# A change to a kernel

A Trainium2 kernel in raw Bass. Each change is traced through the code before it is run; then its result is given, and at the end why.

## The inputs

From the reference program:

~~~python
kernel_name = 'mk_gnn_resnorm_d1_gnn_r8_8d9e11'
_drawn_inputs = setup_inputs
def setup_inputs(seed: int=0):
    np.random.seed(seed)
    _w = jnp.asarray
    def _rec_inputs():
        import jax
        import jax.numpy as jnp
        _gk = jax.random.key(seed)
        x = -0.000202 + 1 * jax.random.normal(jax.random.fold_in(_gk, 1), (6250, 256), jnp.float32)
        src = jax.random.randint(jax.random.fold_in(_gk, 2), (200000,), 0, 6250, jnp.int32)
        dst = jax.random.randint(jax.random.fold_in(_gk, 3), (200000,), 0, 6250, jnp.int32)
        _o = jnp.argsort(dst, stable=True)
        src = src[_o]
        dst = dst[_o]
        return (x, src, dst)
    x, src, dst = _rec_inputs()
    def _L0_gnn_setup():
        import jax, jax.numpy as jnp
        import numpy as np
        N_NODES = 3125
        N_EDGES = 50000
        D = 256
        key = jax.random.key(seed)
        k1, k2, k3, k4, k5 = jax.random.split(key, 5)
        feat = jax.random.normal(k1, (N_NODES, D), dtype=jnp.float32)
        src = jax.random.randint(k2, (N_EDGES,), 0, N_NODES, dtype=jnp.int32)
        dst = jax.random.randint(k3, (N_EDGES,), 0, N_NODES, dtype=jnp.int32)
        a = float(np.sqrt(6.0 / (D + D)))
        W1 = jax.random.uniform(k4, (D, D), minval=-a, maxval=a, dtype=jnp.float32)
        W2 = jax.random.uniform(k5, (D, D), minval=-a, maxval=a, dtype=jnp.float32)
        b = jnp.zeros((D,), dtype=jnp.float32)
        return {'feat': feat, 'W1': W1, 'W2': W2, 'b': b, 'src': src, 'dst': dst}
    _L0_gnn_all = _L0_gnn_setup()
    _L0_gnn_in = {k: v for k, v in _L0_gnn_all.items() if k in ('W1', 'W2', 'b')}
    del _L0_gnn_all
    return {'x': x, 'src': src, 'dst': dst, 'L0_gnn_W1': _L0_gnn_in['W1'], 'L0_gnn_W2': _L0_gnn_in['W2'], 'L0_gnn_b': _L0_gnn_in['b']}
def setup_inputs(seed=0):
    import zlib
    import numpy as np
    out = dict(_drawn_inputs(seed))
    spreads = {'L0_gnn_b': (0.0, 0.8)}
    factors = {'L0_gnn_W2': 5.306}
    for name, (base, spread) in spreads.items():
        noise = np.random.default_rng([zlib.crc32(name.encode()), seed]).standard_normal(out[name].shape)
        drawn = base * np.exp(spread * noise) if base else spread * noise
        out[name] = jnp.asarray(drawn.astype(out[name].dtype))
    for name, factor in factors.items():
        out[name] = (out[name] * factor).astype(out[name].dtype)
    return out
~~~

## The kernel

This version passes the check below. Parts that the changes do not touch are left out, as marked.

~~~python
from contextlib import ExitStack
import concourse.bass as bass
from concourse import mybir
F32 = mybir.dt.float32
F32R = mybir.dt.float32r
BF16 = mybir.dt.bfloat16
I32 = mybir.dt.int32
F16 = mybir.dt.float16
ALU = mybir.AluOpType
ACT = mybir.ActivationFunctionType
AX_X = mybir.AxisListType.X
P = 128
TILES = 8
UNIT = 2
RING = 7
QUARTERS = 4
W = 48
NEAR = 3
LAG = 2
GATHER_BLOCKS = 16
FIRST_SLOT = 17
SLOTS_A_GROUP = (79, 10)
LIST_N = 2
LISTS_W = 4
LIST_STEP = 32
# ... lines 26 to 41 stand in the diff
HOT_RING = 3
PAIR_RING = 4
SPAN = 7
BATCH = 4
SLOTS = 8
def build(nc, x, src, dst, w1, w2, bias, src_t, dst_t, starts, spans, out):
    N, D = x.shape
    E = src.shape[0]
    H = D // P
    BLOCKS = -(-N // P)
    BG = GATHER_BLOCKS
    BD = BLOCKS - BG
    ROWS_LAST = N - (BLOCKS - 1) * P
    HIST_GROUPS = -(-E // (P * HT))
    GROUPS = BG * QUARTERS + 1
    TT = HIST_GROUPS * HT
    GT = -(-(GROUPS + 1) // QUARTERS) * QUARTERS * TILES
    WN = LISTS_W * LIST_N
    WT = LISTS_W
    WB = P // WN
    HT2 = HOT_WINDOWS * WT
    BATCHES = BD * WB // HOT_WINDOWS
    LISTS_B = WB * WT
    SETS = -(-BLOCKS * LISTS_B // P)
    GSETS = BG * LISTS_B // P
    DSETS = SETS - GSETS
    ND0 = BG * P
    LKEYS = LIST_N * BLOCKS
    KEYS = LISTS_W * LKEYS
    TAB = DSETS * P
# ... lines 72 to 81 left out
    with ctx:
        def sb(name, shape, dt):
            return ctx.enter_context(nc.sbuf_tensor(name, shape, dt))
        def sem(name):
# ... lines 86 to 91 stand in the diff
        iota_bps = iota_w[:, P // 2:P].bitcast(BF16)
        w1_sb = sb("w1_sb", [P, H, D], F32)
        w2_sb = sb("w2_sb", [P, H, D], F32)
        bias_sb = sb("bias_sb", [P, D], F32)
# ... lines 96 to 106 stand in the diff
        s_basep = sem("s_basep"); s_setup = sem("s_setup"); s_bcast = sem("s_bcast")
        s_widx = sem("s_widx"); s_wrow = [sem(f"s_wrow{i}") for i in range(SETS)]; s_wkey = sem("s_wkey"); s_lowbits = sem("s_lowbits"); s_lowf = sem("s_lowf")
        s_wtr = sem("s_wtr"); s_wtc = sem("s_wtc"); s_hot1 = sem("s_hot1")
# ... lines 110 to 112 left out
        s_ya = sem("s_ya"); s_p0 = sem("s_p0"); s_r = sem("s_r"); s_p1 = sem("s_p1"); s_p2 = sem("s_p2")
        s_high = sem("s_high")
# ... lines 115 to 121 stand in the diff
            return tables.enter_context(nc.sbuf_tensor(name, shape, dt))
        words = sbt("words", [P, SETS * 2 * P], I32)
        wbits = sbt("wbits", [P, 2, DSETS, P], I32)
# ... lines 125 to 132 left out
        in_set = sbt("in_set", [P, ROW_CHUNKS, SETS], BF16)
        before_set = sbt("before_set", [P, ROW_CHUNKS, SETS], BF16)
        tables.close()
# ... lines 136 to 145 stand in the diff
                return ph1.enter_context(nc.sbuf_tensor(name, shape, dt))
# ... lines 147 to 157 stand in the diff
            held_i = sb1("held_i", [1, GT // TILES], I32)
            held = sb1("held", [1, GT // TILES], F32)
            near = sb1("near", [1, GT // TILES], F32)
            in_reach = sb1("in_reach", [1, GROUPS], F32)
            widx = sb1("widx", [P, SETS], I32)
            hist = ExitStack()
            def sbh(name, shape, dt):
# ... lines 165 to 171 stand in the diff
            iota_i = sbh("iota_i", [P, P], I32)
            start_i = sbh("start_i", [P, P], I32)
            start_h = sbh("start_h", [P, P], F16)
# ... lines 175 to 180 stand in the diff
            lo_step = sbh("lo_step", [P, 2, HT, P], BF16)
            hi_hot1 = sbh("hi_hot1", [P, HI_RING, HT, HI_COLS], BF16)
# ... lines 183 to 186 left out
            def ps1(name, shape):
                return ph1.enter_context(nc.psum_tensor(name, shape, F32))
            base_ps = ps1("base_ps", [P, 512])
# ... lines 190 to 196 stand in the diff
            stepped = sorted(signed + pooled)
            list_batches = ([(k, s, min(4, SETS - s)) for s in range(GSETS, SETS, 4) for k in range(2)]
                            + [(0, s, min(4, GSETS - s)) for s in range(0, GSETS, 4)])
# ... lines 200 to 202 left out
            with nc.Block() as block:
                @block.sync
                def _(sp):
                    sp.dma_start(starts_i[:, :], starts[:, :]).then_inc(s_starts, 16)
                    sp.dma_start(src_i[:, :], src_t[:, :]).then_inc(s_src, 16)
                    sp.dma_start(dst_f[:, :], dst_t[:, 0:GT]).then_inc(s_dst, 16)
                    sp.dma_start(xs[:, 0:BLOCKS - 1, :],
                                 x[0:(BLOCKS - 1) * P, :].rearrange("(c p) d -> p c d", p=P)).then_inc(s_x, 16)
                    sp.wait_ge(s_pad, 1)
                    sp.dma_start(xs[0:ROWS_LAST, BLOCKS - 1, :], x[(BLOCKS - 1) * P:N, :]).then_inc(s_x, 16)
# ... lines 213 to 222 left out
                def _(pool):
# ... lines 224 to 226 left out
                    nc.gpsimd.iota(held_i[0:1, :], pattern=[[P, GT // TILES // QUARTERS], [0, QUARTERS]], base=-LAG * P,
                                   channel_multiplier=0)
# ... lines 229 to 232 left out
                    nc.gpsimd.memset(xs[:, BLOCKS - 1, :], 0.0)
# ... lines 234 to 239 stand in the diff
                    pool.wait_ge(s_widx, 1)
                    nc.gpsimd.nop(nofuse=True)
                    for s in range(SETS):
                        nc.gpsimd.indirect_dma_start(
                            out=words[:, s * 2 * P:(s + 1) * 2 * P], out_offset=None, in_=spans[:, :],
# ... lines 245 to 250 stand in the diff
                        pool.wait_ge(s_differ, at + 1)
                    pool.wait_ge(s_iotab, 1)
                    for i, g in enumerate(pooled):
                        pool.wait_ge(s_pairs1, 2 * (sum(g * HT >= t1 for _, t1 in PAIR_PARTS) + 1))
# ... lines 255 to 263 left out
                def _(dve):
                    n = [0]
                    def link(ins):
                        n[0] += 1
                        ins.then_inc(s_setup, 1)
                        dve.wait_ge(s_setup, n[0])
# ... lines 270 to 281 left out
                    for c0, c1 in BELOW_PARTS:
                        nc.vector.tensor_tensor(starts_below[:, c0:c1, :],
                                                start_h[:, :].unsqueeze(1).to_broadcast([P, c1 - c0, P]),
                                                row_h[:, 1, c0:c1].unsqueeze(2).to_broadcast([P, c1 - c0, P]),
                                                ALU.is_gt).then_inc(s_below, 1)
                    dve.wait_ge(s_src, 16)
                    for t0, t1 in PAIR_PARTS:
                        nc.vector.tensor_single_scalar(bits[:, 0, t0:t1], src_i[:, t0:t1], P - 1, ALU.bitwise_and)
                        nc.vector.tensor_single_scalar(bits[:, 1, t0:t1], src_i[:, t0:t1], 7,
                                                       ALU.arith_shift_right).then_inc(s_bits, 1)
                    nc.vector.tensor_scalar(iota_half[:, :], iota_i[:, :], 0.5, None, ALU.add)
                    nc.vector.tensor_copy(iota_b[:, :], iota_i[:, :]).then_inc(s_iotab, 1)
                    dve.wait_ge(s_iotab, 1)
# ... lines 295 to 301 stand in the diff
                                            ).then_inc(s_widx, 1)
                    def factor_hots(g):
                        part = sum(g * HT >= t1 for _, t1 in PAIR_PARTS)
                        dve.wait_ge(s_pairs1, 2 * (part + 1))
                        at = slice(g * HT, (g + 1) * HT)
# ... lines 307 to 323 left out
                    def gather_tables():
# ... lines 325 to 329 left out
                        for k in range(2):
                            nc.vector.tensor_tensor(rel[:, :, k].rearrange("p (g t) -> p g t", t=TILES),
                                                    dst_f[:, :].rearrange("p (g t) -> p g t", t=TILES),
                                                    base_ps[:, 0:GT // TILES].unsqueeze(2)
                                                    .to_broadcast([P, GT // TILES, TILES]), ALU.subtract)
# ... lines 335 to 386 stand in the diff
                    link(nc.vector.reciprocal(rs[:, :], rtmp[:, :]))
                    link(nc.vector.tensor_tensor(rtmp[:, :], rs[:, :], rs[:, :], ALU.mult))
# ... lines 389 to 391 left out
                    nc.vector.tensor_tensor(rs[:, :], rs[:, :], rtmp[:, :], ALU.mult).then_inc(s_rs, 1)
# ... lines 393 to 400 stand in the diff
                        dve.wait_ge(s_high, c + 1)
                        nc.vector.tensor_tensor(yp[:, b0:b1, D:HALVES * D], xs[:, b0:b1, :],
                                                yp[:, b0:b1, 0:D].bitcast(F32), ALU.subtract)
                    def remainder(c):
# ... lines 405 to 408 left out
                        nc.vector.tensor_tensor(rest[:, c % 2, 0:b1 - b0, :], xs[:, b0:b1, :],
                                                stage[:, c % STAGE, 0:b1 - b0, 0:D], ALU.subtract).then_inc(s_r, 1)
                    def last_part(c):
                        b0, b1 = X_CHUNKS[c]
# ... lines 413 to 440 stand in the diff
                        act.wait_ge(s_bits, i + 1)
# ... lines 442 to 449 left out
                    def steps(i):
# ... lines 451 to 456 left out
                        else:
# ... lines 458 to 460 left out
                            for t in range(HT):
                                last = nc.scalar.activation(lo_step[:, k % 2, t, :], iota_b[:, :], ACT.Sign,
                                                            bias=half_lo[:, g * HT + t:g * HT + t + 1])
                        last.then_inc(s_step, 1)
                    def list_table(b):
                        k, s, m = list_batches[b]
                        act.wait_ge(s_wtr, b + 1)
                        into = tab[:, k, (s - GSETS) * P:(s - GSETS + m) * P] if s >= GSETS else tab_g[:, s * P:(s + m) * P]
                        nc.scalar.copy(into, wt_ps[:, b % 2, 0:m * P]).then_inc(s_wtc, 1)
                    for i in range(len(stepped)):
                        if i == kept_by[0] - 1:
                            act.wait_ge(s_lowbits, 1)
                            nc.scalar.copy(wkey[:, GSETS:, 0, :], wbits[:, 0, :, :]).then_inc(s_lowf, 1)
                        for b in range(len(list_batches)):
# ... lines 475 to 480 stand in the diff
                    nc.scalar.activation(rtmp[:, :], deg[:, :], ACT.Sqrt).then_inc(s_sqrt, 1)
# ... lines 482 to 507 left out
                def _(pe):
# ... lines 509 to 523 left out
                    def histogram(g):
                        pe.wait_ge(s_hot1, g + 1)
                        if g in stepped:
                            pe.wait_ge(s_step, stepped.index(g) + 1)
                            into, low = step_ps, (lo_hotp[:, pooled.index(g) % G_RING, :, :] if g in pooled
                                                  else lo_step[:, signed.index(g) % 2, :, :])
                        else:
                            into, low = hist_ps, lo_hot1[:, plain.index(g) % 2, :, :]
# ... lines 532 to 534 left out
                        last.then_inc(s_hist, 1)
# ... lines 536 to 549 stand in the diff
                            turn_lists(turn_at[g])
# ... lines 551 to 553 left out
                    pe.wait_ge(s_stepsum, 1)
# ... lines 555 to 569 stand in the diff
                return ph2.enter_context(nc.sbuf_tensor(name, shape, dt))
# ... lines 571 to 586 stand in the diff
            stats = sb2("stats", [P, 2, 6], F32)
            mv = sb2("mv", [P, 2, 2], F32)
# ... lines 589 to 598 left out
            emb_ps = ps2("emb_ps", [P, 512])
# ... lines 600 to 612 left out
            s_g0 = sem("s_g0")
# ... lines 614 to 619 stand in the diff
            CW = H * W
            UNITS = TILES // UNIT
            SPLIT = [BLOCKS * i // WB for i in range(WB + 1)]
            DENSE = 1
# ... lines 624 to 627 left out
            ACC_AFTER = 3
# ... lines 629 to 635 left out
            def gathered_from(b):
                at = group_slot(last_group(b + LAG)) + ACC_AFTER
# ... lines 638 to 652 left out
            ends = sorted([((d + 2) * WB, DENSE, d) for d in range(BD)] + [(gathered_from(b), 0, b) for b in range(BG)])
# ... lines 654 to 656 left out
            end_of = {(k, b): n for n, (_, k, b) in enumerate(ends)}
            def ends_due(u, after):
                return [end_at[u - after]] if u - after in end_at else []
# ... lines 660 to 665 stand in the diff
                @block.sync
                def _(sp):
                    def load(n):
                        at, m = node_block(n) * P, rows_in(n)
                        sp.dma_start(xb[0:m, n % 2, :], x[at:at + m, :]).then_inc(s_xb[n % 2], 16)
                    load(0)
                    load(1)
                    for n in range(len(ends)):
                        at, m = node_block(n) * P, rows_in(n)
                        sp.wait_ge(s_o, n + 1)
                        sp.dma_start(out[at:at + m, :], emb[0:m, n % 2, :]).then_inc(s_out[n % 2], 16)
                        if n + 2 < len(ends):
                            load(n + 2)
                    for k in range(2):
                        sp.wait_ge(s_out[k], 16 * len(range(k, len(ends), 2)))
                @block.gpsimd
                def _(pool):
# ... lines 683 to 700 left out
                def _(act):
# ... lines 702 to 718 left out
                    def block_sums(b):
                        j = b + LAG
                        act.wait_ge(s_near, j)
                        if b >= 1:
                            act.wait_ge(s_g0, b)
                        nc.scalar.copy(gb[:, :, :], gT[:, (j % 2) * H:(j % 2) * H + H, 0:P]).then_inc(s_gb, 1)
                    def low_sums(n):
                        _, _, b = ends[n]
                        at = node_block(n)
# ... lines 728 to 730 left out
                        nc.scalar.activation(low_sum[:, :], g_ps[:, b % 2, D:HALVES * D], ACT.Copy,
                                             scale=rs[:, at:at + 1]).then_inc(s_lowsum, 1)
                    def copy_uvT(n):
                        act.wait_ge(s_uvT, n + 1)
                        if n >= 1:
                            act.wait_ge(s_prod, n)
                        nc.scalar.copy(uvT[:, :, :], uvT_ps[:, :].rearrange("p (h n) -> p h n", n=P)
                                       ).then_inc(s_uvc, 1)
# ... lines 739 to 745 stand in the diff
                    def row_std(n):
# ... lines 747 to 770 left out
                def _(pe):
# ... lines 772 to 815 left out
                    def turn_sums(b):
                        pe.wait_ge(s_gb, b + 1)
                        if b >= 1:
                            pe.wait_ge(s_uv, end_of[0, b - 1] + 1)
                        pe.wait_ge(s_acc, sum(slot <= gathered_at[b] for slot in slots))
                        for h in range(H):
                            last = nc.tensor.transpose(grp_ps[:, GAT + h * P:GAT + (h + 1) * P], gb[:, h, :], ident[:, :])
                        last.then_inc(s_g0, 1)
# ... lines 824 to 832 left out
                    def weights(n):
# ... lines 834 to 839 stand in the diff
                                                        start=(i == 0 and h == 0), stop=(i == 1 and h == H - 1))
                        last.then_inc(s_prod, 1)
# ... lines 842 to 857 left out
                def _(dve):
# ... lines 859 to 867 left out
                    def accumulate(g):
# ... lines 869 to 871 left out
                        base = nc.vector.value_load(base_i[0:1, g:g + 1], min_val=0, max_val=NEAR * P)
# ... lines 873 to 877 left out
                        at = gT[:, (j % 2) * H:(j % 2) * H + H, bass.ds(base, W)]
                        nc.vector.tensor_tensor(at, at, grp_ps[:, 0:CW].rearrange("p (h w) -> p h w", h=H),
                                                ALU.add).then_inc(s_acc, 1)
# ... lines 881 to 888 left out
                    def place_hots(Q, k):
                        dve.wait_ge(s_pairs, Q + 1)
# ... lines 891 to 897 stand in the diff
                        if k == 1:
                            last.then_inc(s_lo, 1)
                    links = [0]
                    def link(ins):
                        links[0] += 1
                        ins.then_inc(s_v, 1)
                        dve.wait_ge(s_v, links[0])
                    def sums(n):
                        _, k, b = ends[n]
                        e, at = n % 2, node_block(n)
                        if k == DENSE:
                            dve.wait_ge(s_lowsum, b + 1)
                        else:
                            dve.wait_ge(s_g0, b + 1)
# ... lines 912 to 917 stand in the diff
                                                           op0=ALU.mult, op1=ALU.add).then_inc(s_whole, 1)
                            dve.wait_ge(s_whole, b + 1)
                            nc.vector.tensor_tensor(uv[:, 0, :], uv[:, 1, :], xb[:, e, :], ALU.add)
                            nc.vector.tensor_tensor(uv[:, 1, :], uv[:, 1, :], xb[:, e, :], ALU.mult).then_inc(s_uv, 1)
                        else:
                            g_in = grp_ps[:, GAT:GAT + D]
                            nc.vector.scalar_tensor_tensor(out=uv[:, 0, :], in0=g_in, scalar=rs[:, at:at + 1],
# ... lines 925 to 933 stand in the diff
                                                            in1=bias_sb[:, :], op0=ALU.mult, op1=ALU.add))
                        nc.vector.scalar_tensor_tensor(out=emb[:, e, :], in0=emb[:, e, :], scalar=0.01,
                                                       in1=emb[:, e, :], op0=ALU.mult, op1=ALU.max).then_inc(s_emb, 1)
                    def residual(n):
# ... lines 938 to 946 left out
                        nc.vector.tensor_scalar(veps[:, e:e + 1], mv[:, e, 1:2], 1e-5, None, ALU.add).then_inc(s_var, 1)
                    def layer_norm(n):
# ... lines 949 to 951 left out
                        nc.vector.tensor_scalar(emb[:, e, :], emb[:, e, :], mv[:, e, 0:1], rstd[:, e:e + 1],
                                                ALU.subtract, ALU.mult).then_inc(s_o, 1)
# ... lines 954 to 956 left out
                    for u in range(ALL):
# ... lines 958 to 962 left out
                        if u in hot_at:
# ... lines 964 to 969 stand in the diff
                            if g % QUARTERS == 0:
# ... lines 971 to 981 left out
        with ph3:
# ... lines 983 to 1044 left out
            with nc.Block() as block:
# ... lines 1046 to 1150 left out
                def _(dve):
                    with when_general(nc.vector):
# ... lines 1153 to 1159 left out
                        def link(ins, n, at):
                            ins.then_inc(q_v, 1)
                            dve.wait_ge(q_v, n * LINKS3 + at)
# ... lines 1163 to 1202 left out
                        nc.vector.sem_inc(q_emb, 1)
# ... lines 1204 to 1210 left out
def kernel(**inputs):
# ... lines 1212 to 1221 left out
    edges = {k: _np.asarray(inputs[k]) for k in ('src', 'dst')}
    E = edges['src'].shape[0]
    rows = -(-E // LIST_STEP)
# ... lines 1225 to 1231 stand in the diff
                    ('dst_t', padded['dst'].reshape(tiles, P).T.astype(_np.float32)),
                    ('starts', starts), ('spans', spans)):
# ... lines 1234 to 1241 left out
~~~

## The check

Each version is built for the chip and then run in the instruction-level simulator with its race detector on. The run must end, and the outputs must be finite and agree with the reference within bounds. A version can fail by a data race, a semaphore race, a deadlock, NaN or inf, wrong values, a read of memory that it has not written, or a refusal by the build. The simulator fills memory that was never written with NaN and refuses most reads of bytes that still belong to an earlier tile. The race detector takes semaphore waits and drains, with what follows from them, as order. Queue order serves between TensorE's matmuls and transposes, except in the row-tile case below; on another engine it does not order a compute instruction's write after an earlier compute instruction's read, whatever the distance. It also counts as data races, when nothing orders them, two engines on one PSUM bank and 32-partition quadrant, reads included; two matmuls from different row tiles of one tiling mode into one bank and quadrant; and two Pool instructions in which different Q7 cores both read or both write the same 16 partitions, the cores being counted from each operand's start partition. A wait on an engine's compute instruction covers its earlier compute instructions. Most reads of SBUF or PSUM bytes last written under another tensor's name are refused, padding included.

## Change 1, to the kernel above

~~~diff
--- before.py
+++ after.py
@@ -26,16 +26,16 @@
 PAD_ID = 8191
 PARTS = 3
 HALVES = 2
-X_CHUNKS = ((0, 4), (4, 11), (11, 18), (18, 25), (25, 32), (32, 39), (39, 45), (45, 49))
+X_CHUNKS = ((0, 2), (2, 8), (8, 14), (14, 20), (20, 26), (26, 32), (32, 38), (38, 44), (44, 49))
 STAGE = 3
 HT = 16
 HI_COLS = 50
 HI_RING = 6
 G_RING = 3
 FIRST_TURNS = 'VVVSVVVSVVS' * 2
-LATER_TURNS = 'VGVSVGVVGVSGVVGV'
+LATER_TURNS = 'VGVGVVGVSVGVGVGV'
 TABLES_AT = 8
-KEYS_AT = 16
+KEYS_AT = 22
 TURN_STEP = 2
 LAST_SOONER = 3
 HOT_WINDOWS = 2
@@ -86,6 +86,8 @@
             return ctx.enter_context(nc.semaphore(name))
         ident = sb("ident", [P, P], F32)
         ones_b = sb("ones_b", [P, 1], BF16)
+        minus_b = sb("minus_b", [P, 1], BF16)
+        ones_f = sb("ones_f", [P, 1], F32)
         numbers = ExitStack()
         iota_w = numbers.enter_context(nc.psum_tensor("iota_w", [P, 512], F32))
         iota_ps = iota_w[:, 0:P // 2].bitcast(F16)
@@ -96,11 +98,15 @@
         idx_tab = sb("idx_tab", [P, GT], I32)
         rel = sb("rel", [P, GT, 2], F16)
         base_i = sb("base_i", [1, GT // TILES], I32)
-        tab = sb("tab", [P, 2, TAB], F16)
+        tab = sb("tab", [P, 2, TAB], BF16)
+        tab_g = sb("tab_g", [P, GSETS * P], BF16)
+        steps_at = sb("steps_at", [P, 2, LIST_N], BF16)
         rs = sb("rs", [P, BLOCKS], F32)
         has = sb("has", [P, BLOCKS], F32)
         general = sb("general", [1, 1], I32)
         reached = sb("reached", [1, 1], F32)
+        met = sb("met", [P, 2], F32)
+        degrees = sb("degrees", [P, BLOCKS], F32)
         s_iota = sem("s_iota"); s_pad = sem("s_pad"); s_const = sem("s_const"); s_w = sem("s_w")
         s_starts = sem("s_starts"); s_src = sem("s_src"); s_dst = sem("s_dst")
         s_x = sem("s_x")
@@ -115,7 +121,7 @@
         s_differ = sem("s_differ"); s_bits = sem("s_bits"); s_pairs1 = sem("s_pairs1"); s_half = sem("s_half")
         s_step = sem("s_step"); s_steps = sem("s_steps"); s_stepsum = sem("s_stepsum")
         s_below = sem("s_below")
-        s_mask = sem("s_mask"); s_masks = sem("s_masks"); s_indeg = sem("s_indeg"); s_insum = sem("s_insum"); s_inall = sem("s_inall"); s_flag = sem("s_flag")
+        s_limits = sem("s_limits"); s_tables = sem("s_tables"); s_square = sem("s_square"); s_met = sem("s_met")
         s_ystore = [sem(f"s_ystore{i}") for i in range(STAGE)]
         tables = ExitStack()
         def sbt(name, shape, dt):
@@ -136,10 +142,6 @@
         yp = sb("yp", [P, BLOCKS, HALVES * D], F32R)
         wedge = words[:, :].rearrange("p (s k e) -> p s k e", k=2, s=SETS)
         wkey = words[:, :].bitcast(F32).rearrange("p (s k e) -> p s k e", k=2, s=SETS)
-        MASKS = LIST_N * SETS * P // 2
-        masks = words[:, 0:MASKS].bitcast(BF16).rearrange("p (l i) -> p l i", i=LIST_N)
-        mine, met = (words[:, MASKS + i * GT:MASKS + i * GT + GROUPS * TILES].bitcast(F32) for i in range(2))
-        assert MASKS + 2 * GT <= SETS * 2 * P
         ph1 = ExitStack()
         with ph1:
             def sb1(name, shape, dt):
@@ -147,11 +149,9 @@
             xs = sb1("xs", [P, BLOCKS, D], F32)
             deg = sb1("deg", [P, BLOCKS], F32)
             rtmp = sb1("rtmp", [P, BLOCKS], F32)
-            degrees = sb1("degrees", [P, BLOCKS], F32)
-            met_sum = sb1("met_sum", [P, 1], F32)
-            in_sums = sb1("in_sums", [P, 2], F32)
-            in_edges = sb1("in_edges", [P, 1], F32)
-            ones_f = sb1("ones_f", [P, 1], F32)
+            limits = sb1("limits", [P, 3], F32)
+            offset = sb1("offset", [P, GROUPS * TILES], F32)
+            side = sb1("side", [P, GROUPS * TILES], BF16)
             ones = sb1("ones", [1, P], F32)
             thr_i = sb1("thr_i", [P, SETS], I32)
             thr = sb1("thr", [P, SETS], F32)
@@ -165,7 +165,6 @@
                 return hist.enter_context(nc.sbuf_tensor(name, shape, dt))
             dst_f = sbh("dst_f", [P, GT], F32)
             starts_i = sbh("starts_i", [P, ROW_CHUNKS], I32)
-            tab_g = sbh("tab_g", [P, GSETS * P], F16)
             iota_b = sbh("iota_b", [P, P], BF16)
             iota_h = sbh("iota_h", [P, P], F16)
             iota_half = sbh("iota_half", [P, P], BF16)
@@ -175,6 +174,7 @@
             ones_w = sbh("ones_w", [P, P], BF16)
             zeros_b = sbh("zeros_b", [P, P], BF16)
             differ = sbh("differ", [P, P], F32)
+            ident_b = sbh("ident_b", [P, P], F32)
             step_sums = sbh("step_sums", [P, BLOCKS], F32)
             lo_hot1 = sbh("lo_hot1", [P, 2, HT, P], BF16)
             lo_hotp = sbh("lo_hotp", [P, G_RING, HT, P], BF16)
@@ -190,7 +190,6 @@
             hist_ps = ps1("hist_ps", [P, 512])
             below_ps = ps1("below_ps", [P, 512])
             step_ps = ps1("step_ps", [P, 512])
-            in_ps = ps1("in_ps", [P, 512])
             wt_ps = ps1("wt_ps", [P, 2, 512])
             turns = (FIRST_TURNS + LATER_TURNS * HIST_GROUPS)[:HIST_GROUPS]
             signed, pooled, plain = ([g for g in range(HIST_GROUPS) if turns[g] == of] for of in 'SGV')
@@ -234,6 +233,8 @@
                     nc.gpsimd.memset(ident[:, :], 0.0)
                     nc.gpsimd.memset(ones_b[:, :], 1.0)
                     nc.gpsimd.memset(ones_f[:, :], 1.0)
+                    nc.gpsimd.memset(minus_b[:, :], -1.0)
+                    nc.gpsimd.memset(ident_b[:, :], 0.0)
                     nc.gpsimd.memset(differ[:, :], 0.0)
                     nc.gpsimd.drain().then_inc(s_pad, 1)
                     pool.wait_ge(s_pad, 1)
@@ -245,6 +246,15 @@
                             in_offset=bass.IndirectOffsetOnAxis(ap=widx[:, s:s + 1], axis=0)).then_inc(s_wrow[s], 16)
                     nc.gpsimd.affine_select(out=ident[:, :], in_=ident[:, :], compare_op=ALU.not_equal, fill=1.0,
                                             base=0, pattern=[[-1, P]], channel_multiplier=1).then_inc(s_const, 1)
+                    nc.gpsimd.affine_select(out=ident_b[:, :], in_=ident_b[:, :], compare_op=ALU.not_equal,
+                                            fill=float(BLOCKS), base=0, pattern=[[-1, P]], channel_multiplier=1
+                                            ).then_inc(s_const, 1)
+                    for i in range(2):
+                        for k in range(LIST_N):
+                            nc.gpsimd.memset(steps_at[:, i, k:k + 1], float((i + k) * BLOCKS))
+                    for i, limit in enumerate((-(W - 1) / 2, (W / 2) ** 2, ND0 - 0.5)):
+                        last = nc.gpsimd.memset(limits[:, i:i + 1], limit)
+                    last.then_inc(s_limits, 1)
                     for at, (base, fill) in enumerate(((0, 0.5), (1, -0.5), (-(P - 1), 0.5))):
                         nc.gpsimd.affine_select(out=differ[:, :], in_=differ[:, :], compare_op=ALU.not_equal, fill=fill,
                                                 base=base, pattern=[[-1, P]], channel_multiplier=1).then_inc(s_differ, 1)
@@ -295,7 +305,7 @@
                     nc.vector.tensor_copy(iota_w[:, 0:P // 2], iota_h[:, :].bitcast(F32))
                     nc.vector.tensor_copy(iota_w[:, P // 2:P], iota_b[:, :].bitcast(F32)).then_inc(s_iotap, 1)
                     dve.wait_ge(s_iotap, 1)
-                    nc.vector.tensor_copy(thr[:, :], thr_i[:, :])
+                    nc.vector.tensor_scalar(thr[:, :], thr_i[:, :], -1.0, None, ALU.mult)
                     link(nc.vector.tensor_copy(held[0:1, :], held_i[0:1, :]))
                     dve.wait_ge(s_bcast, 1)
                     nc.vector.tensor_scalar(widx[:, :], below_ps[:, 0:SETS], -1.0, 0.0, ALU.add, ALU.max
@@ -335,52 +345,23 @@
                         link(nc.vector.tensor_scalar(in_reach[:, :], near[0:1, 0:GROUPS], float(P), float(NEAR * P),
                                                      ALU.max, ALU.min))
                         link(nc.vector.tensor_tensor(in_reach[:, :], in_reach[:, :], near[0:1, 0:GROUPS], ALU.is_equal))
-                        link(nc.vector.reduce_sum(reached[0:1, :], in_reach[:, :], axis=AX_X))
+                        nc.vector.reduce_sum(reached[0:1, :], in_reach[:, :], axis=AX_X).then_inc(s_tables, 1)
                     def list_keys():
                         for i in range(SETS):
                             dve.wait_ge(s_wrow[i], 16)
-                        nc.vector.tensor_single_scalar(wbits[:, 0, :, :], wedge[:, GSETS:, 0, :], P - 1, ALU.bitwise_and)
-                        nc.vector.tensor_single_scalar(wbits[:, 1, :, :], wedge[:, GSETS:, 0, :], 7, ALU.arith_shift_right)
-                        link(nc.vector.tensor_tensor(wkey[:, :, 1, :], wedge[:, :, 1, :],
-                                                     thr[:, :].unsqueeze(2).to_broadcast([P, SETS, P]), ALU.subtract))
-                        nc.vector.sem_inc(s_lowbits, 1)
-                        link(nc.vector.tensor_scalar(wkey[:, :, 1, :], wkey[:, :, 1, :], -1.0, float(LIST_N),
-                                                     ALU.max, ALU.min))
+                        nc.vector.tensor_single_scalar(wbits[:, 0, :, :], wedge[:, GSETS:, 0, :], P - 1, ALU.bitwise_and
+                                                       ).then_inc(s_lowbits, 1)
+                        link(nc.vector.tensor_single_scalar(wbits[:, 1, :, :], wedge[:, GSETS:, 0, :], 7,
+                                                            ALU.arith_shift_right))
                         nc.vector.scalar_tensor_tensor(out=wkey[:, GSETS:, 1, :], in0=wkey[:, GSETS:, 1, :],
                                                        scalar=float(BLOCKS), in1=wbits[:, 1, :, :],
                                                        op0=ALU.mult, op1=ALU.add).then_inc(s_wkey, 1)
-                    def list_masks():
-                        dve.wait_ge(s_wtc, len(list_batches))
-                        for at, keys, step in ((slice(0, GSETS * P), tab_g[:, :], 1.0),
-                                               (slice(GSETS * P, SETS * P), tab[:, 0, :], float(BLOCKS))):
-                            nc.vector.tensor_single_scalar(masks[:, at, 1], keys, step, ALU.is_ge).then_inc(s_mask, 1)
-                        for i, (at, keys, step) in enumerate(((slice(0, GSETS * P), tab_g[:, :], 1.0),
-                                                              (slice(GSETS * P, SETS * P), tab[:, 0, :], float(BLOCKS)))):
-                            dve.wait_ge(s_mask, i + 1)
-                            nc.vector.scalar_tensor_tensor(out=masks[:, at, 0], in0=keys, scalar=0.0, in1=masks[:, at, 1],
-                                                           op0=ALU.is_ge, op1=ALU.subtract).then_inc(s_mask, 1)
-                        for i, (at, keys, step) in enumerate(((slice(0, GSETS * P), tab_g[:, :], 1.0),
-                                                              (slice(GSETS * P, SETS * P), tab[:, 0, :], float(BLOCKS)))):
-                            dve.wait_ge(s_mask, i + 3)
-                            last = nc.vector.scalar_tensor_tensor(out=masks[:, at, 1], in0=keys, scalar=LIST_N * step,
-                                                                  in1=masks[:, at, 1], op0=ALU.is_lt, op1=ALU.mult)
-                        last.then_inc(s_masks, 1)
-                    def edges_met():
-                        dve.wait_ge(s_masks, 1)
-                        link(nc.vector.tensor_single_scalar(mine[:, :], dst_f[:, 0:GROUPS * TILES], float(ND0), ALU.is_lt))
-                        link(nc.vector.scalar_tensor_tensor(out=met[:, :], in0=rel[:, 0:GROUPS * TILES, 0], scalar=0.0,
-                                                            in1=mine[:, :], op0=ALU.is_ge, op1=ALU.mult))
-                        link(nc.vector.scalar_tensor_tensor(out=mine[:, :], in0=rel[:, 0:GROUPS * TILES, 0],
-                                                            scalar=float(W), in1=met[:, :], op0=ALU.is_lt, op1=ALU.mult))
-                        link(nc.vector.reduce_sum(met_sum[:, :], mine[:, :], axis=AX_X))
                     for g in range(HIST_GROUPS):
                         if g == TABLES_AT:
                             gather_tables()
                         if g == KEYS_AT:
                             list_keys()
                         factor_hots(g)
-                    list_masks()
-                    edges_met()
                     dve.wait_ge(s_histall, 1)
                     nc.vector.tensor_scalar(deg[:, :], hist_ps[:, 0:BLOCKS], 1.0, None, ALU.max).then_inc(s_deg, 1)
                     dve.wait_ge(s_sqrt, 1)
@@ -393,8 +374,6 @@
                     dve.wait_ge(s_rs, 1)
                     def high_half(c):
                         b0, b1 = X_CHUNKS[c]
-                        if c == 0:
-                            dve.wait_ge(s_indeg, 1)
                         nc.vector.tensor_copy(yp[:, b0:b1, 0:D], xs[:, b0:b1, :]).then_inc(s_high, 1)
                     def low_half(c):
                         b0, b1 = X_CHUNKS[c]
@@ -413,28 +392,13 @@
                         dve.wait_ge(s_p1, c + 1)
                         nc.vector.tensor_tensor(stage[:, c % STAGE, 0:b1 - b0, 2 * D:3 * D], rest[:, c % 2, 0:b1 - b0, :],
                                                 stage[:, c % STAGE, 0:b1 - b0, D:2 * D], ALU.subtract).then_inc(s_p2, 1)
-                    def in_degrees():
-                        dve.wait_ge(s_indeg, 1)
-                        nc.vector.tensor_copy(degrees[:, :], in_ps[:, 0:BLOCKS])
-                        link(nc.vector.tensor_scalar(has[:, :], in_ps[:, 0:BLOCKS], 0.0, None, ALU.is_gt))
-                        nc.vector.reduce_sum(in_sums[:, 0:1], degrees[:, :], axis=AX_X)
-                        link(nc.vector.reduce_sum(in_sums[:, 1:2], degrees[:, BG:], axis=AX_X))
-                        link(nc.vector.tensor_tensor(in_sums[:, 0:1], in_sums[:, 0:1], in_sums[:, 1:2], ALU.add))
-                        nc.vector.tensor_tensor(in_edges[:, :], in_sums[:, 0:1], met_sum[:, :], ALU.add).then_inc(s_insum, 1)
-                    def flag():
-                        dve.wait_ge(s_inall, 1)
-                        nc.vector.tensor_scalar(general[0:1, :], in_ps[0:1, P:P + 1], reached[0:1, 0:1],
-                                                float(2 * E + GROUPS), ALU.add, ALU.not_equal).then_inc(s_flag, 1)
                     for c in range(CHUNKS):
                         remainder(c)
                         high_half(c)
                         if c >= 1:
                             last_part(c - 1)
                         low_half(c)
-                        if c == 4:
-                            in_degrees()
                     last_part(CHUNKS - 1)
-                    flag()
                 @block.scalar
                 def _(act):
                     for i, (t0, t1) in enumerate(PAIR_PARTS):
@@ -475,6 +439,16 @@
                             if kept_by[b] == i:
                                 list_table(b)
                         steps(i)
+                    act.wait_ge(s_tables, 1)
+                    act.wait_ge(s_limits, 1)
+                    nc.scalar.activation(offset[:, :], rel[:, 0:GROUPS * TILES, 0], ACT.Square, bias=limits[:, 0:1]
+                                         ).then_inc(s_square, 1)
+                    nc.scalar.activation(side[:, :], dst_f[:, 0:GROUPS * TILES], ACT.Sign, scale=-1.0,
+                                         bias=limits[:, 2:3], accum_out=met[:, 0:1]).then_inc(s_met, 1)
+                    act.wait_ge(s_square, 1)
+                    act.wait_ge(s_met, 1)
+                    nc.scalar.activation(side[:, :], offset[:, :], ACT.Sign, scale=-1.0, bias=limits[:, 1:2],
+                                         accum_out=met[:, 1:2]).then_inc(s_met, 1)
                     act.wait_ge(s_steps, 1)
                     nc.scalar.copy(step_sums[:, :], step_ps[:, 0:BLOCKS]).then_inc(s_stepsum, 1)
                     act.wait_ge(s_deg, 1)
@@ -536,14 +510,20 @@
                     def turn_lists(b):
                         k, s, m = list_batches[b]
                         if b == 0:
-                            pe.wait_ge(s_const, 1)
+                            pe.wait_ge(s_const, 2)
                             pe.wait_ge(s_wkey, 1)
                             pe.wait_ge(s_lowf, 1)
                         if b >= 2:
                             pe.wait_ge(s_wtc, b - 1)
                         for i in range(m):
-                            last = nc.tensor.transpose(wt_ps[:, b % 2, i * P:(i + 1) * P],
-                                                       wkey[:, s + i, 1 - k, :], ident[:, :])
+                            into = wt_ps[:, b % 2, i * P:(i + 1) * P]
+                            if k == 1:
+                                last = nc.tensor.transpose(into, wkey[:, s + i, 0, :], ident[:, :])
+                            else:
+                                nc.tensor.matmul(into, wkey[:, s + i, 1, :], ident[:, :] if s >= GSETS else ident_b[:, :],
+                                                 start=True, stop=False)
+                                last = nc.tensor.matmul(into, thr[:, s + i:s + i + 1].to_broadcast([P, P]), ident_b[:, :],
+                                                        start=False, stop=True)
                         last.then_inc(s_wtr, 1)
                     for g in range(HIST_GROUPS):
                         if g in turn_at:
@@ -555,15 +535,6 @@
                     pe.wait_ge(s_differ, 3)
                     nc.tensor.matmul(hist_ps[:, 0:BLOCKS], differ[:, :], step_sums[:, :],
                                      start=False, stop=True).then_inc(s_histall, 1)
-                    pe.wait_ge(s_masks, 1)
-                    for b in range(BLOCKS):
-                        last = nc.tensor.matmul(in_ps[:, b:b + 1],
-                                                masks[:, b * LISTS_B:(b + 1) * LISTS_B, :].rearrange("p l i -> p (l i)"),
-                                                ones_b[:, :], start=True, stop=True)
-                    last.then_inc(s_indeg, 1)
-                    pe.wait_ge(s_insum, 1)
-                    nc.tensor.matmul(in_ps[0:1, P:P + 1], in_edges[:, :], ones_f[:, :],
-                                     start=True, stop=True).then_inc(s_inall, 1)
         ph2 = ExitStack()
         with ph2:
             def sb2(name, shape, dt):
@@ -571,16 +542,19 @@
             def ps2(name, shape, dt=F32):
                 return ph2.enter_context(nc.psum_tensor(name, shape, dt))
             hot = sb2("hot", [P, 2, TILES, W], BF16)
-            pairs = sb2("pairs", [P, PAIR_RING, 2, HT2, 2], F16)
-            lo_hot = sb2("lo_hot", [P, HOT_RING, HT2, P], F16)
-            key_hot = sb2("key_hot", [P, HOT_RING, HT2, LKEYS], F16)
+            pairs = sb2("pairs", [P, PAIR_RING, 2, HT2, 2], BF16)
+            lo_hot = sb2("lo_hot", [P, HOT_RING, HT2, P], BF16)
+            key_hot = sb2("key_hot", [P, HOT_RING, HT2, LKEYS], BF16)
+            masks = sb2("masks", [P, 2, 2, LISTS_B, LIST_N], BF16)
+            tally = sb2("tally", [P, 3], F32)
+            edges = sb2("edges", [P, 1], F32)
             gb = sb2("gb", [P, H, P], F32)
             xb = sb2("xb", [P, 2, D], F32)
             low_sum = sb2("low_sum", [P, D], F32)
             uv = sb2("uv", [P, 2, D], F32)
             uvT = sb2("uvT", [P, 2 * H, P], F32)
             emb = sb2("emb", [P, 2, D], F32)
-            squares = sb2("squares", [P, D], BF16)
+            squares = uv[:, 0, 0:D // 2].bitcast(BF16)
             ss = sb2("ss", [P, 2], F32)
             nrm = sb2("nrm", [P, 2], F32)
             inv = sb2("inv", [P, 2], F32)
@@ -614,6 +588,7 @@
             s_uv = sem("s_uv"); s_uvT = sem("s_uvT"); s_uvc = sem("s_uvc"); s_prod = sem("s_prod")
             s_emb = sem("s_emb"); s_sq = sem("s_sq"); s_norm = sem("s_norm"); s_v = sem("s_v")
             s_var = sem("s_var"); s_std = sem("s_std"); s_o = sem("s_o")
+            s_mask = sem("s_mask"); s_tally = sem("s_tally"); s_flag = sem("s_flag")
             s_xb = [sem("s_xb0"), sem("s_xb1")]
             s_out = [sem("s_out0"), sem("s_out1")]
             GAT = 192
@@ -660,6 +635,11 @@
             def node_block(n):
                 _, k, b = ends[n]
                 return b + BG if k == DENSE else b
+            couples = sorted((end_of[k, b], k, tuple(range(b, min(b + 2, count))))
+                             for k, count in ((0, BG), (DENSE, BD)) for b in range(0, count, 2))
+            assert all(at >= i for i, (at, _, _) in enumerate(couples))
+            TALLY = len(couples)
+            FLAG = TALLY + 1
             def rows_in(n):
                 return ROWS_LAST if node_block(n) == BLOCKS - 1 else P
             with nc.Block() as block:
@@ -739,7 +719,7 @@
                     def row_norm(n):
                         e = n % 2
                         act.wait_ge(s_emb, n + 1)
-                        nc.scalar.activation(squares[:, :], emb[:, e, :], ACT.Square, accum_out=ss[:, e:e + 1]
+                        nc.scalar.activation(squares, emb[:, e, :], ACT.Square, accum_out=ss[:, e:e + 1]
                                              ).then_inc(s_sq, 1)
                         act.wait_ge(s_sq, n + 1)
                         nc.scalar.activation(nrm[:, e:e + 1], ss[:, e:e + 1], ACT.Sqrt).then_inc(s_norm, 1)
@@ -834,6 +814,16 @@
                         pe.wait_ge(s_uvc, n + 1)
                         if n >= 1:
                             pe.wait_ge(s_emb, n)
+                        if n < TALLY:
+                            pe.wait_ge(s_mask, n + 1)
+                            for j, _ in enumerate(couples[n][2]):
+                                for i, sign in enumerate((ones_b, minus_b)):
+                                    nc.tensor.matmul(emb_ps[:, D + j:D + j + 1],
+                                                     masks[:, j, i, :, :].rearrange("p l k -> p (l k)"), sign[:, :],
+                                                     start=(i == 0), stop=(i == 1))
+                        if n == FLAG:
+                            pe.wait_ge(s_tally, 1)
+                            nc.tensor.matmul(emb_ps[0:1, D:D + 1], edges[:, :], ones_f[:, :], start=True, stop=True)
                         for i, w in enumerate((w1_sb, w2_sb)):
                             for h in range(H):
                                 last = nc.tensor.matmul(emb_ps[:, 0:D], uvT[:, i * H + h, :], w[:, h, :],
@@ -891,7 +881,7 @@
                         cols, hots = ((LKEYS, key_hot), (P, lo_hot))[k]
                         last = nc.vector.tensor_tensor(
                             hots[:, Q % HOT_RING, :, :].rearrange("p t (c two) -> p t c two", two=2),
-                            iota_ps[:, 0:cols].rearrange("p (c two) -> p c two", two=2).unsqueeze(1)
+                            iota_bps[:, 0:cols].rearrange("p (c two) -> p c two", two=2).unsqueeze(1)
                             .to_broadcast([P, HT2, cols // 2, 2]),
                             pairs[:, Q % PAIR_RING, k, :, :].unsqueeze(2).to_broadcast([P, HT2, cols // 2, 2]),
                             ALU.is_equal)
@@ -912,6 +902,7 @@
                         dve.wait_ge(s_xb[e], (n // 2 + 1) * 16)
                         if n >= 1:
                             dve.wait_ge(s_uvT, n)
+                            dve.wait_ge(s_sq, n)
                         if k == DENSE:
                             nc.vector.scalar_tensor_tensor(out=uv[:, 1, :], in0=g_ps[:, b % 2, 0:D],
                                                            scalar=rs[:, at:at + 1], in1=low_sum[:, :],
@@ -925,9 +916,38 @@
                                                            in1=xb[:, e, :], op0=ALU.mult, op1=ALU.add)
                             nc.vector.scalar_tensor_tensor(out=uv[:, 1, :], in0=g_in, scalar=rs[:, at:at + 1],
                                                            in1=xb[:, e, :], op0=ALU.mult, op1=ALU.mult).then_inc(s_uv, 1)
+                    def list_masks(n):
+                        if n >= 1:
+                            dve.wait_ge(s_prod, n)
+                        _, k, blocks = couples[n]
+                        keys = tab[:, 0, :] if k == DENSE else tab_g
+                        for j, b in enumerate(blocks):
+                            last = nc.vector.tensor_tensor(
+                                masks[:, j, :, :, :],
+                                keys[:, b * LISTS_B:(b + 1) * LISTS_B].unsqueeze(1).unsqueeze(3)
+                                .to_broadcast([P, 2, LISTS_B, LIST_N]),
+                                steps_at[:, :, :].unsqueeze(2).to_broadcast([P, 2, LISTS_B, LIST_N]), ALU.is_ge)
+                        last.then_inc(s_mask, 1)
+                    def in_degrees(n):
+                        if n < TALLY:
+                            _, k, blocks = couples[n]
+                            at = slice(blocks[0] + BG, blocks[-1] + BG + 1) if k == DENSE else slice(blocks[0], blocks[-1] + 1)
+                            nc.vector.tensor_copy(degrees[:, at], emb_ps[:, D:D + len(blocks)])
+                            link(nc.vector.tensor_scalar(has[:, at], emb_ps[:, D:D + len(blocks)], 0.0, None, ALU.is_gt))
+                        if n == TALLY:
+                            nc.vector.reduce_sum(tally[:, 0:1], degrees[:, :], axis=AX_X)
+                            nc.vector.reduce_sum(tally[:, 1:2], degrees[:, BG:], axis=AX_X)
+                            link(nc.vector.tensor_tensor(tally[:, 2:3], met[:, 0:1], met[:, 1:2], ALU.add))
+                            link(nc.vector.scalar_tensor_tensor(out=tally[:, 2:3], in0=tally[:, 2:3], scalar=0.5,
+                                                                in1=tally[:, 0:1], op0=ALU.mult, op1=ALU.add))
+                            nc.vector.tensor_tensor(edges[:, :], tally[:, 2:3], tally[:, 1:2], ALU.add).then_inc(s_tally, 1)
+                        if n == FLAG:
+                            nc.vector.tensor_scalar(general[0:1, :], emb_ps[0:1, D:D + 1], reached[0:1, 0:1],
+                                                    float(2 * E + GROUPS), ALU.add, ALU.not_equal).then_inc(s_flag, 1)
                     def embed(n):
                         e, at = n % 2, node_block(n)
                         dve.wait_ge(s_prod, n + 1)
+                        in_degrees(n)
                         if n >= 2:
                             dve.wait_ge(s_out[e], n // 2 * 16)
                         link(nc.vector.scalar_tensor_tensor(out=emb[:, e, :], in0=emb_ps[:, 0:D], scalar=has[:, at:at + 1],
@@ -964,6 +984,8 @@
                             one_hots(hot_at[u])
                         for n in ends_due(u, SUMS_AFTER):
                             sums(n)
+                            if n < TALLY:
+                                list_masks(n)
                         if u in acc_at:
                             accumulate(acc_at[u])
                             g = acc_at[u] + 1
@@ -1225,7 +1247,8 @@
     tiles = -(-E // (P * HT)) * HT
     padded = {k: _np.pad(v, (0, tiles * P - E), constant_values=PAD_ID) for k, v in edges.items()}
     cols = -(-rows // P)
-    spans = _np.stack([_np.lib.stride_tricks.sliding_window_view(padded[k], P)[:rows * LIST_STEP:LIST_STEP]
+    words = {'src': padded['src'], 'dst': padded['dst'].astype(_np.float32).view(_np.int32)}
+    spans = _np.stack([_np.lib.stride_tricks.sliding_window_view(words[k], P)[:rows * LIST_STEP:LIST_STEP]
                        for k in ('src', 'dst')], axis=1).reshape(rows, 2 * P)
     starts = _np.pad(edges['dst'][::LIST_STEP], (0, cols * P - rows), constant_values=PAD_ID).reshape(P, cols)
     for name, a in (('src_t', padded['src'].reshape(tiles, P).T),
~~~

### Trace

1. Hunks in order.
- Constants: X_CHUNKS gets nine parts, LATER_TURNS is redrawn, KEYS_AT goes 16→22.
- New sb: minus_b, ones_f, steps_at, met. degrees and tab_g are hoisted, and tab/tab_g become BF16.
- Semaphores s_mask, s_tally, s_flag move to phase 2. s_limits, s_tables, s_square, s_met are new.
- masks/mine/met views over `words` go. limits, offset, side, ident_b are added. in_ps goes.
- Pool: more memsets, ident_b, steps_at, limits.
- DVE: thr is negated and list_keys is rewritten. list_masks, edges_met, in_degrees and flag leave phase 1.
- ACT: three activations that count edges.
- PE: turn_lists uses matmul pairs, and the in-degree matmuls move to phase 2 in emb_ps.
- Phase 2: BF16 hots, squares aliases uv, couples/TALLY/FLAG, list_masks(n), in_degrees(n).
- Host: dst words are now float bits.

2. Sizes. N=6250 gives BLOCKS=49, BG=16, BD=33. LISTS_B=64, SETS=ceil(3136/128)=25, GSETS=8, DSETS=17. HIST_GROUPS=98, GROUPS=65. list_batches has 5·2+2=12 entries. Couples number 8+17=25, so TALLY=25 and FLAG=26, both below 49 ends. X_CHUNKS still tiles 0..49, with at most 6 blocks a part.

3. Are ident_b and limits ready? ident_b is memset before `drain().then_inc(s_pad, 1)` and `pool.wait_ge(s_pad, 1)`. Its affine_select raises s_const to 2, and PE waits `pe.wait_ge(s_const, 2)`. The limits memsets end with s_limits, which ACT waits for. steps_at is written before them on the same engine, so the s_limits completion covers it, and its reader is in a later Block. These close.

4. Key arithmetic. The host gives dst as float bits, so `wkey[:, GSETS:, 1, :]` holds a float dst; times 49 plus src>>7 it stays below 2^24. In the transpose, matmul(lhsT=wkey, rhs=ident) gives wkey[n, m]. The second matmul adds -thr[n]·49 through ident_b. For s<GSETS the first also uses ident_b, giving 49·(dst-thr). BF16 holds integers to 256 exactly, and the values that matter are -1..98. Larger ones round but stay above 98. The values agree with steps_at 0, 49, 98.

5. The PSUM groups there: every piece opens with start=True and closes before the next piece opens in the bank. The bits cleared belong only to finished pieces, so no sum is lost.

6. list_keys, first instruction:
`tensor_single_scalar(wbits[:, 0, ...], wedge[:, GSETS:, 0, :], P - 1, bitwise_and).then_inc(s_lowbits, 1)`.
Second instruction:
`link(tensor_single_scalar(wbits[:, 1, ...], wedge[:, GSETS:, 0, :], 7, arith_shift_right))`.
Before the change, `sem_inc(s_lowbits, 1)` came after a `link` that followed both instructions. That link's wait covered both reads of wedge[..., 0, :]. Now s_lowbits reaches 1 when the mask alone has completed.

7. Who waits on s_lowbits? ACT does: `act.wait_ge(s_lowbits, 1)`, then `nc.scalar.copy(wkey[:, GSETS:, 0, :], wbits[:, 0, :, :])`. wkey and wedge are both `words[:, :]` under the same rearrange, one bitcast to F32. So ACT writes sets 8..24, k=0, 128 words each: 17·128=2176 words a partition. These are exactly the bytes the DVE shift reads. With s_lowbits=1, the shift may not have begun or may be under way. Is there an order from shift to copy? The shift's own increment is s_setup, on which only DVE is seen to wait. s_wkey follows it, but its wait is in PE's turn_lists. Nothing in the printed ACT lines waits on either.

8. Could an earlier ACT wait imply the shift is done? It would have to stem from DVE work after list_keys, that is from factor_hots(22) onward, seen through s_hot1 and s_hist. FIRST_TURNS puts S at 3, 7, 10, 14, 18, 21. From group 22, 'VGVGVVGVSV...' puts G at 23, 25, 28, 32 and S at 30. lo_step has two slots, so signed 30 reuses the slot of signed 18: that implies only hist of 18. lo_hotp has three slots, so the pooled groups 23, 25 and 28 reuse nothing, and 32 would be first to need hist of 23. The copy stands at `kept_by[0] - 1`, one step ahead of the first list table. kept_by and turn_at are in omitted lines. PE's first turn itself waits for s_lowf, so the copy cannot depend on histograms past that turn. With KEYS_AT=22 and TURN_STEP=2, a placement before the step of group 32 leaves the copy unordered.

9. Consequence: the shift could also read float low bits instead of src and give wrong high parts. The unordered read and write come before any such value is used.

10. ACT sums. offset is read after s_square, side is overwritten after s_met reaches 1, and rel is complete by s_tables, whose increment comes on a later DVE instruction. Total: with A edges below ND0 and all T in reach, 0.5·(2A-T+2B-T)=A when B=T. Adding degrees once, plus the dense ones again, gives 2E. This holds.

11. squares over uv[:, 0, 0:128]. ACT's write waits for s_emb n+1, which lies behind s_prod, s_uvc and the PE transposes of uv. DVE's next sums waits `dve.wait_ge(s_sq, n)`. That requires embed(n-1) to precede sums(n) on DVE; the schedule lines are partly omitted, so no finding rests on it.

12. emb_ps column D and up: it is within 512 columns, and PE writes after `pe.wait_ge(s_emb, n)`, which follows in_degrees(n-1) on DVE. masks rewriting waits s_prod n. minus_b, ones_f and met have writers in phase 1. `has` is filled by the asserted couple order and by link. These close.

13. Ranking. The one fault found is step 6–7: s_lowbits is signalled one instruction too soon, and ACT overwrites src words that DVE's shift still reads. It is in phase 1, ahead of all other new accesses. The remaining doubt is the hidden kept_by placement. The forecast is a data race in SBUF on `words`.

Verdict before the run: it fails with a data race (chance of passing: 14 in 100).

### Result

The version failed with a data race.

~~~text
RaceCondition: Single-core race (core 0)
WRITE(words) without proper synchronization with prior op READ(words) which is DVE instruction #68, but this WRITE is only synchronized with DVE instructions through #67.
Prior Instruction I-442 : DVE TensorScalarPtr out=[dt.int32@wbits_set+2176:[[4352, 128], [1, 2176]]] in=[dt.int32@words_set+2048:[[6400, 128], [256, 17], [1, 128]], 7] op0=AluOpType.arith_shift_right reverse0=False op1=AluOpType.bypass reverse1=False apply_transpose=False is_tensor_scalar_addr=False is_scalar_tensor_tensor=False is_tensor_tensor_scan=False negate_second_output=False  update:S[s_setup]++1
Current Instruction I-957 : ACT TensorCopy wait:S[s_lowbits]>=1 out=[dt.float32@words_set+2048:[[6400, 128], [256, 17], [1, 128]]] in=[dt.int32@wbits_set:[[4352, 128], [1, 2176]]]  update:S[s_lowf]++1
~~~

## Trying a fix

Steps 6 and 7 found it. The prior read, DVE #68, is the shift by 7 on `words`; the write is ACT's copy into `wkey`. `s_lowbits>=1` orders it only through #67, the mask. The increment must follow the shift's completion, which `link` already awaits.

~~~diff
--- before.py
+++ after.py
@@ -350,8 +350,8 @@
                         for i in range(SETS):
                             dve.wait_ge(s_wrow[i], 16)
-                        nc.vector.tensor_single_scalar(wbits[:, 0, :, :], wedge[:, GSETS:, 0, :], P - 1, ALU.bitwise_and
-                                                       ).then_inc(s_lowbits, 1)
+                        nc.vector.tensor_single_scalar(wbits[:, 0, :, :], wedge[:, GSETS:, 0, :], P - 1, ALU.bitwise_and)
                         link(nc.vector.tensor_single_scalar(wbits[:, 1, :, :], wedge[:, GSETS:, 0, :], 7,
                                                             ALU.arith_shift_right))
+                        nc.vector.sem_inc(s_lowbits, 1)
                         nc.vector.scalar_tensor_tensor(out=wkey[:, GSETS:, 1, :], in0=wkey[:, GSETS:, 1, :],
                                                        scalar=float(BLOCKS), in1=wbits[:, 1, :, :],
~~~

`link` waits for the shift and so for the mask before it; `sem_inc` then releases ACT, as the passing kernel did. `s_lowbits` still rises once, no space is added, and no new wait can close a cycle. The remaining risk is a fault the race hid: `squares` laid over `uv` needs `embed(n-1)` before `sums(n)`, and that schedule is partly left out. A pass is more likely than not. Chance of passing: 72 in 100.

The patched version deadlocked.

~~~text
DeadlockException: Deadlock detected!
simulate(): machine quiescent with 11 timeline(s) still parked — deadlock:
  Core 0: ACT waits for DVE, DVE waits for ACT.
  The program has branches, so an instruction said to be still to come may never run.
  Core 0: ACT is stuck at I-7597 (Activation, kernel.py:722): s_emb (Sem197) is 47 and must be >= 48. DVE I-20778 (TensorScalarPtr, kernel.py:955) would add 1, but comes 5 instructions after I-20770, where DVE is stuck; 1 more instruction would add to it.
  Core 0: DVE is stuck at I-20770 (TensorScalarPtr, kernel.py:907): s_sq (Sem198) is 47 and must be >= 48. ACT I-7597 (Activation, kernel.py:722) would add 1, but ACT is stuck at it; 1 more instruction would add to it.
[cut]
~~~

### A second try, on top of the first

The first fault is gone: the race on `words` no longer shows, and the run now ends in a deadlock that it hid. ACT's I-7597 at line 722 is `row_norm(47)`, waiting for `s_emb` 48, which only `embed(47)` raises. DVE's I-20770 is `sums(48)`, waiting for `s_sq` 48, and `embed(47)` comes later on DVE. The message is cut after these two. The wait guards `squares` laid over `uv`; dropping it alone would let row 47's squares overwrite sum 48, so the alias is the fault. `squares` needs bytes that are dead there. `masks[:, 0]` has 2 * 64 * 2 = 256 BF16 elements, and it is written only for ends 0 to 24. The `s_sq` wait then belongs in `list_masks`, which adds no bytes.

~~~diff
--- before.py
+++ after.py
@@ -555,5 +555,5 @@
             uvT = sb2("uvT", [P, 2 * H, P], F32)
             emb = sb2("emb", [P, 2, D], F32)
-            squares = uv[:, 0, 0:D // 2].bitcast(BF16)
+            squares = masks[:, 0, :, :, :].rearrange("p i l k -> p (i l k)")
             ss = sb2("ss", [P, 2], F32)
             nrm = sb2("nrm", [P, 2], F32)
@@ -903,5 +903,4 @@
                         if n >= 1:
                             dve.wait_ge(s_uvT, n)
-                            dve.wait_ge(s_sq, n)
                         if k == DENSE:
                             nc.vector.scalar_tensor_tensor(out=uv[:, 1, :], in0=g_ps[:, b % 2, 0:D],
@@ -920,4 +919,5 @@
                         if n >= 1:
                             dve.wait_ge(s_prod, n)
+                            dve.wait_ge(s_sq, n)
                         _, k, blocks = couples[n]
                         keys = tab[:, 0, :] if k == DENSE else tab_g
~~~

For ends up to 24 the same wait, moved just behind `sums(n)`, was already met in the run that reached count 47. ACT's write follows PE's mask reads through `s_prod` and `s_emb`; the next masks follow ACT's write through `s_sq`. After end 24 no masks remain, so the tail needs no such wait. The space total is unchanged. A wrong flag or value not yet compared is the main remaining risk. Chance of passing: 85 in 100.

The patched version passed the check.

The first patch removed the race and bared a deadlock; the second cures that too. The order that the reuse of `masks` needs is kept for ends 1 to 24, and later `sums(n)` are freed of `s_sq`. Given up is the overlay of `squares` on `uv`. The patched version was not run on a chip.

## Why change 1 failed

The first rule, from the statement of the check, is that a wait on an engine's compute instruction covers that instruction and its engine's earlier compute instructions, never one after it. Before the change, `sem_inc` followed a later `link`, whose wait covered both reads.

The second rule is that an engine may not wait for work that itself needs a later instruction of the same engine. It follows from each engine issuing its waits in the order of its code. Before the change, `squares` was a tile of its own and `sums` had no `s_sq` wait, so the order of `sums(n)` and `embed(n-1)` did not matter to it.

For the race a chip is exposed too: the Trainium skill's architecture page calls unsynced concurrent access to the same memory by independent engines a real hazard. If ACT overtook the shift, float bits of the low part would be shifted as if they were source ids.

The trace in hindsight. The forecast of a data race on `words` was right, and steps 6 and 7 decided it. The message settles step 8's doubt, which rested on the left-out `kept_by` and `turn_at`: no earlier wait covered the shift.

Step 11 came to the second fault and let it go. It names the condition, that `embed(n-1)` must precede `sums(n)` on DVE, and the second run shows it broken at the tail. The condition decides whether the wait can be met at all, so leaving it open left a deadlock unforeseen, one that the race hid by stopping the run first.

Step 13 is false in "ahead of all other new accesses": the `ident_b` and `minus_b` memsets and the negated `thr` write are new too and come earlier. The ranking survives. Step 1 is loose on two names: `s_tally` is new and does not move, and `ones_f` is hoisted out of `ph1`, not new. Neither bears on the verdict.

To carry over. When a signal is moved from after several reads onto the first of them, list every later instruction that still reads the bytes which the waiting engine overwrites, through all views of the same buffer. When a tile is laid over another and a wait is added to guard it, check that nothing the wait needs comes later on the waiting engine, at the tail of the schedule too.
